# A change to a kernel

A Trainium2 kernel in raw Bass. Each change is traced through the code before it is run; then its result is given, and at the end why.

## The inputs

From the reference program:

~~~python
kernel_name = 'mk_adj_preln_d2_adj_r2_76f7c5'
~~~

The reference program's inputs, by name, type and shape:

~~~text
x: float32 [1354, 256]
adj: int32 [1354, 1354]
L0_gnn_a: float32 [512, 1]
L1_gnn_in_W: float32 [256, 256]
L1_gnn_in_b: float32 [256]
L1_gnn_out_W: float32 [256, 256]
L1_gnn_out_b: float32 [256]
L1_gnn_r_W: float32 [256, 768]
L1_gnn_r_b: float32 [256]
L1_gnn_z_W: float32 [256, 768]
L1_gnn_z_b: float32 [256]
L1_gnn_h_W: float32 [256, 768]
L1_gnn_h_b: float32 [256]
L1_gnn_o1_W: float32 [256, 256]
L1_gnn_o1_b: float32 [256]
L1_gnn_o2_W: float32 [256, 256]
L1_gnn_o2_b: float32 [256]
~~~

## The kernel

This version passes the check below.

~~~python
from contextlib import ExitStack
import concourse.bass as bass
from concourse import mybir
ALU = mybir.AluOpType
ACT = mybir.ActivationFunctionType
F32 = mybir.dt.float32
F32R = mybir.dt.float32r
I32 = mybir.dt.int32
P = 128
BANK = 512
STEPS = 5
EPS = 1e-5
NEG_BIG = 9000000000000000.0
SLOTS = 11264
Z, R, H = 0, 1, 2
def gat_ggnn_kernel(nc, x, adj, a, in_W, in_b, out_W, out_b, r_W, r_b, z_W, z_b, h_W, h_b,
                    o1_W, o1_b, o2_W, o2_b, out):
    N, DIM = x.shape
    assert DIM == 2 * P and N % 2 == 0
    NT = -(-N // P)
    LAST = N - (NT - 1) * P
    rows = [P] * (NT - 1) + [LAST]
    FT = NT - 1
    G3 = 3 * DIM
    TPC = BANK // P
    starts = list(range(0, N, BANK))
    chunks = [(c0, min(BANK, N - c0)) for c0 in starts]
    NC = len(chunks)
    LC = NC - 1
    assert NC == 3
    chunk_tiles = [[t for t in range(NT) if t * P // BANK == c] for c in range(NC)]
    early_tiles = [t for t in range(NT) if t * P // BANK < LC]
    late_tiles = chunk_tiles[LC]
    x1_dram = nc.dram_tensor("x1_scratch", (N, DIM), F32).ap()
    oT_dram = nc.dram_tensor("oT_scratch", (P, 4 * DIM), F32).ap()
    ctx = ExitStack()
    with ctx:
        base = -(-nc.sbuf_base // 32) * 32
        def place(name, shape, dtype, offset):
            words = 1
            for n in shape[1:]:
                words *= n
            offset += offset % 8
            assert base + offset + 4 * words <= nc.sbuf_usable_end, (name, offset)
            return nc.alloc_sbuf_tensor_at(name, shape, dtype, offset=base + offset, align_bytes=8), \
                offset + 4 * words
        A_rows, at = place("A_rows", [P, NT, N], F32R, 0)
        cols_at = at
        A_cols, at = place("A_cols", [P, NT, N], F32R, at)
        ident_r, at = place("ident_r", [P, P], F32R, at)
        degree_col, at = place("degree_col", [P, NT], F32, at)
        ones, at = place("ones", [P, P], F32R, at)
        beta, at = place("beta", [P, 2, 6], F32, at)
        gate_b, at = place("gate_b", [P, 6], F32, at)
        arena = at
        W_hi, at = place("W_hi", [P, 6, G3], F32R, arena)
        W_lo, at = place("W_lo", [P, 6, G3], F32R, at)
        nodes_at = at
        S_hi, lo_at = place("S_hi", [P, NT, DIM], F32R, nodes_at)
        S_lo, at = place("S_lo", [P, NT, DIM], F32R, lo_at)
        ST, at = place("ST", [P, 2, N], F32, at)
        uv_at = at
        UV_hi, at = place("UV_hi", [P, 4, BANK], F32R, at)
        UV_lo, at = place("UV_lo", [P, 4, BANK], F32R, at)
        SC_hi, at = place("SC_hi", [P, 2, BANK], F32R, at)
        SC_lo, at = place("SC_lo", [P, 2, BANK], F32R, at)
        tmp, at = place("tmp", [P, BANK], F32, at)
        degree_at = at
        DEG, at = place("DEG", [P, 2, N], F32, at)
        scores, at = place("scores", [P, 2, N], F32, arena)
        leaky_even, at = place("leaky_even", [P, N], F32, at)
        b_row, at = place("b_row", [P, N], F32, at)
        row_copy, _ = place("row_copy", [P, N], F32, at)
        centred, at = place("centred", [P, NT, DIM], F32, at)
        assert at <= nodes_at
        PT, at = place("PT", [P, 2, NT, P], F32, nodes_at)
        h, at = place("h", [P, NT, DIM], F32, lo_at)
        product, at = place("product", [P, NT, DIM], F32, nodes_at)
        W_f32, at = place("W_f32", [P, 6, G3], F32, uv_at)
        X, at = place("X", [P, NT, DIM], F32, at)
        assert at <= degree_at + 4 * N
        leaky_odd, at = place("leaky_odd", [P, N], F32, degree_at + 4 * N)
        leaky = [leaky_even, leaky_odd]
        at = uv_at - 4 * chunks[LC][1]
        stats, at = place("stats", [P, NT, 6], F32, at)
        mean_var, at = place("mean_var", [P, NT, 2], F32, at)
        std, at = place("std", [P, NT], F32, at)
        neg_mean, at = place("neg_mean", [P, NT], F32, at)
        rstd, at = place("rstd", [P, NT], F32, at)
        newton, at = place("newton", [P, NT], F32, at)
        a_col, at = place("a_col", [P, NT], F32, at)
        b_col, at = place("b_col", [P, NT], F32, at)
        row_max, at = place("row_max", [P, NT], F32, at)
        neg_max, at = place("neg_max", [P, NT], F32, at)
        row_sum, at = place("row_sum", [P, NT], F32, at)
        warm, at = place("warm", [P, 2], F32, at)
        inv_sum, at = place("inv_sum", [P, NT], F32, at)
        assert at <= uv_at
        gate_nat, at = place("gate_nat", [P, 3, 2, G3], F32, cols_at)
        gate_T, at = place("gate_T", [P, 4, G3], F32, at)
        msg_nat, at = place("msg_nat", [P, 2, 2, DIM], F32, at)
        msg_bias, at = place("msg_bias", [P, 2, DIM], F32, at)
        bias_product, at = place("bias_product", [P, 12, DIM], F32, at)
        a_bc, at = place("a_bc", [P, 2, DIM], F32, at)
        o_nat, at = place("o_nat", [P, 2, 2, DIM], F32, at)
        oT_out, at = place("oT_out", [P, 2, 2, DIM], F32, at)
        assert at <= 2 * cols_at
        o_T, at = place("o_T", [P, 2, 2, DIM], F32, 0)
        o1_bias, at = place("o1_bias", [P, 2], F32, at)
        o2_bias, at = place("o2_bias", [P, DIM], F32, at)
        x1_back, at = place("x1_back", [P, NT, DIM], F32, at)
        result, at = place("result", [P, NT, DIM], F32, at)
        assert at <= cols_at
        YT, at = place("YT", [P, 2, N], F32, cols_at)
        def f32(ap):
            return ap.bitcast(F32)
        ident = f32(ident_r[:, :])
        uvp = ctx.enter_context(nc.psum_tensor("uvp", [P, 4, BANK], F32))
        gp = ctx.enter_context(nc.psum_tensor("gp", [P, 4, BANK], F32))
        def sem(name):
            return ctx.enter_context(nc.semaphore(name))
        a_in, msg_in, bias_in, gate_b_in = sem("a_in"), sem("msg_in"), sem("bias_in"), sem("gate_b_in")
        x_in = [sem(f"x_in{q}") for q in range(NC)]
        gate_in = [sem(f"gate_in{g}") for g in range(3)]
        adj_in = [sem(f"adj_in{t}") for t in range(NT)]
        o_nat_in, oT_stored = sem("o_nat_in"), sem("oT_stored")
        x1_out, o_in, x1_in, result_out = sem("x1_out"), sem("o_in"), sem("x1_in"), sem("result_out")
        ident_ready = sem("ident_ready")
        var_ready, std_ready = sem("var_ready"), sem("std_ready")
        mean_ready, centred_ready = sem("mean_ready"), sem("centred_ready")
        b_ready, b_full, b_copied, a_ready = sem("b_ready"), sem("b_full"), sem("b_copied"), sem("a_ready")
        wt_full, wt_copied = sem("wt_full"), sem("wt_copied")
        fused_full, fused_copied = sem("fused_full"), sem("fused_copied")
        beta_ready, h_ready, late_h_ready = sem("beta_ready"), sem("h_ready"), sem("late_h_ready")
        row_summed, row_summed_odd = sem("row_summed"), sem("row_summed_odd")
        at_full, at_copied = sem("at_full"), sem("at_copied")
        leaky_ready, score_ready, prob_ready = sem("leaky_ready"), sem("score_ready"), sem("prob_ready")
        pt_full, pt_copied = sem("pt_full"), sem("pt_copied")
        att_full, x1_ready = sem("att_full"), sem("x1_ready")
        w_hi_ready, w_ready = sem("w_hi_ready"), sem("w_ready")
        ln2_ready, ln2_T_full, st_ready = (sem(n) for n in
                                                        ("ln2_ready", "ln2_T_full", "st_ready"))
        degree_full, degree_ready = sem("degree_full"), sem("degree_ready")
        uv_full, uv_hi, uv_ready = sem("uv_full"), sem("uv_hi"), sem("uv_ready")
        sc_ready = sem("sc_ready")
        r_full, r_sum, r_act, r_used, rs_ready = (sem(n) for n in
                                                  ("r_full", "r_sum", "r_act", "r_used", "rs_ready"))
        z_full, z_sum, z_act = sem("z_full"), sem("z_sum"), sem("z_act")
        h_full, h_sum, h_act = sem("h_full"), sem("h_sum"), sem("h_act")
        updated = sem("updated")
        t_full, t_hi, t_ready = sem("t_full"), sem("t_hi"), sem("t_ready")
        oT_full, oT_copied, y_full, y_ready = sem("oT_full"), sem("oT_copied"), sem("y_full"), sem("y_ready")
        r_out_full, x1b_ready, result_ready = sem("r_out_full"), sem("x1b_ready"), sem("result_ready")
        dve_done, loop_done = sem("dve_done"), sem("loop_done")
        pool_done = sem("pool_done")
        b_banks = [uvp[:, 2, :], uvp[:, 3, :], gp[:, 1, :]]
        y_banks = [uvp[:, 2, :], uvp[:, 3, :], uvp[:, 0, :], uvp[:, 1, :], gp[:, 0, :], gp[:, 1, :]]
        out_banks = [gp[:, 2, :], gp[:, 3, :], uvp[:, 2, :], uvp[:, 3, :]]
        ln2_banks = [gp[:, 0, :], gp[:, 1, :], gp[:, 2, :], uvp[:, 3, :], gp[:, 3, :], uvp[:, 0, :]]
        fills = [list(range(q, min(q + TPC, NT))) for q in range(0, NT, TPC)]
        NF = len(fills)
        H_SPLIT = 3
        block = ctx.enter_context(nc.Block())
        @block.sync
        def _(sp):
            gates = ((Z, z_W, z_b), (R, r_W, r_b), (H, h_W, h_b))
            for q in range(NC):
                t0, t1 = chunk_tiles[q][0], min(chunk_tiles[q][-1] + 1, FT)
                sp.dma_start(X[:, t0:t1, :],
                             x[t0 * P:t1 * P, :].rearrange("(t p) d -> p t d", p=P)).then_inc(x_in[q], 16)
                if q == 0:
                    sp.dma_start(a_bc[:, :, :].rearrange("p k d -> p (k d)"),
                                 a.rearrange("k o -> o k").to_broadcast([P, 2 * DIM])).then_inc(a_in, 16)
                if q == LC:
                    sp.dma_start(X[0:LAST, FT, :], x[FT * P:N, :]).then_inc(x_in[LC], 16)
                    for k, w in enumerate((in_W, out_W)):
                        sp.dma_start(msg_nat[:, k, :, :], w.rearrange("(c p) k -> p c k", p=P)).then_inc(msg_in, 16)
                g, w, _ = gates[q]
                sp.dma_start(gate_nat[:, g, :, :], w.rearrange("(c p) k -> p c k", p=P)).then_inc(gate_in[g], 16)
            for k, b in enumerate((in_b, out_b)):
                sp.dma_start(msg_bias[:, k, :], b.rearrange("(o m) -> o m", o=1).to_broadcast([P, DIM])).then_inc(bias_in, 16)
            with nc.allow_non_contiguous_dma(reason="256 biases, one to a partition"):
                for g, _, b in gates:
                    sp.dma_start(gate_b[:, 2 * g:2 * g + 2], b.rearrange("(c p) -> p c", p=P)).then_inc(gate_b_in, 16)
            for k, w in enumerate((o1_W, o2_W)):
                sp.dma_start(o_nat[:, k, :, :], w.rearrange("(c p) k -> p c k", p=P)).then_inc(o_nat_in, 16)
            sp.wait_ge(oT_copied, 2)
            sp.dma_start(oT_dram, oT_out[:, :, :, :].rearrange("p k c m -> p (k c m)")).then_inc(oT_stored, 16)
            for t in range(NT):
                sp.wait_ge(x1_ready, t + 1)
                sp.dma_start(x1_dram[t * P:t * P + rows[t], :], X[0:rows[t], t, :]).then_inc(x1_out, 16)
            sp.wait_ge(uv_full, 4 * NC * STEPS)
            sp.wait_ge(oT_stored, 16)
            sp.dma_start(o_T[:, :, :, :].rearrange("p k c m -> p (k c m)"), oT_dram).then_inc(o_in, 16)
            with nc.allow_non_contiguous_dma(reason="256 biases, one to a partition"):
                sp.dma_start(o1_bias[:, :], o1_b.rearrange("(c p) -> p c", p=P)).then_inc(o_in, 16)
            sp.dma_start(o2_bias[:, :], o2_b.rearrange("(o m) -> o m", o=1).to_broadcast([P, DIM])).then_inc(x1_in, 16)
            sp.dma_start(x1_back[:, 0:FT, :], x1_dram[0:FT * P, :].rearrange("(t p) d -> p t d", p=P)).then_inc(x1_in, 16)
            sp.dma_start(x1_back[0:LAST, FT, :], x1_dram[FT * P:N, :]).then_inc(x1_in, 16)
            n = 0
            for t in range(0, NT, 2):
                n += 1
                sp.wait_ge(result_ready, min(t + 2, NT))
                if t + 1 < FT:
                    sp.dma_start(out[t * P:(t + 2) * P, :].rearrange("(t p) d -> p t d", p=P),
                                 result[:, t:t + 2, :]).then_inc(result_out, 16)
                else:
                    sp.dma_start(out[t * P:t * P + rows[t], :], result[0:rows[t], t, :]).then_inc(result_out, 16)
                    if t + 1 < NT:
                        n += 1
                        sp.dma_start(out[FT * P:N, :], result[0:LAST, FT, :]).then_inc(result_out, 16)
            sp.wait_ge(result_out, 16 * n)
            sp.wait_ge(x1_out, 16 * NT)
        @block.gpsimd
        def _(pool):
            pool.memset(ident, 0.0).then_inc(pool_done, 1)
            pool.wait_ge(pool_done, 1)
            pool.affine_select(out=ident_r[:, :], in_=ident, compare_op=ALU.not_equal, fill=1.0,
                               base=0, pattern=[[-1, P]], channel_multiplier=1).then_inc(ident_ready, 1)
            pool.memset(f32(ones[:, :]), 1.0).then_inc(ident_ready, 1)
            pool.wait_ge(gate_in[H], 16)
            for t in range(NT):
                pool.dma_start(A_rows[0:rows[t], t, :], adj[t * P:t * P + rows[t], :]).then_inc(adj_in[t], 16)
        @block.scalar
        def _(act):
            act.wait_ge(ident_ready, 2)
            act.activation(warm[:, 0:1], f32(ones[:, 0:1]), ACT.Sqrt)
            def gate_blocks(g):
                for pair in range(3):
                    f = 3 * g + pair
                    act.wait_ge(wt_full, f + 1)
                    dst = gate_T if pair < 2 else W_f32
                    kk = 2 * pair if pair < 2 else 4
                    act.activation(dst[:, kk:kk + 2, g * DIM:(g + 1) * DIM],
                                   gp[:, f % 4, :].rearrange("p (k m) -> p k m", k=2), ACT.Copy).then_inc(wt_copied, 1)
            for c in range(NC):
                act.wait_ge(mean_ready, c + 1)
                for t in chunk_tiles[c]:
                    act.activation(centred[0:rows[t], t, :], X[0:rows[t], t, :], ACT.Relu,
                                   bias=neg_mean[0:rows[t], t:t + 1]).then_inc(centred_ready, 1)
                if c == LC:
                    act.wait_ge(var_ready, 1)
                    act.activation(std[:, :], mean_var[:, :, 1], ACT.Sqrt).then_inc(std_ready, 1)
                if c < LC:
                    gate_blocks(c)
            act.activation(warm[:, 1:2], f32(ones[:, 0:1]), ACT.Exp)
            def fused(f):
                act.wait_ge(fused_full, f + 1)
                if f < 4:
                    act.activation(W_f32[:, f, 0:BANK], uvp[:, f, :], ACT.Copy).then_inc(fused_copied, 1)
                else:
                    act.activation(W_f32[:, f - 4, BANK:G3], gp[:, f - 4, 0:G3 - BANK],
                                   ACT.Copy).then_inc(fused_copied, 1)
            def leaky_scores(t):
                if t == 1:
                    act.wait_ge(a_ready, 2)
                if t >= 2:
                    act.wait_ge(score_ready, t - 1)
                act.activation(leaky[t % 2][0:rows[t], :], b_row[0:rows[t], :], ACT.Identity,
                               bias=a_col[0:rows[t], t:t + 1]).then_inc(leaky_ready, 1)
            def scale_h(tiles):
                for t in tiles:
                    p = rows[t]
                    act.activation(h[0:p, t, :], centred[0:p, t, :], ACT.Identity,
                                   scale=rstd[0:p, t:t + 1]).then_inc(h_ready, 1)
            fused(0)
            fused(1)
            for q, tiles in enumerate(fills):
                n = min(N, (tiles[-1] + 1) * P) - tiles[0] * P
                act.wait_ge(b_full, q + 1)
                act.activation(b_row[:, tiles[0] * P:tiles[0] * P + n], b_banks[q][:, 0:n], ACT.Copy).then_inc(b_copied, 1)
            act.wait_ge(b_copied, NF)
            act.wait_ge(a_ready, 1)
            leaky_scores(0)
            gate_blocks(H)
            fused(2)
            scale_h(range(H_SPLIT))
            fused(3)
            for k in range(2):
                act.wait_ge(oT_full, k + 1)
                act.activation(oT_out[:, k, :, :], uvp[:, k, :].rearrange("p (c m) -> p c m", c=2),
                               ACT.Copy).then_inc(oT_copied, 1)
            leaky_scores(1)
            def columns(t):
                p = rows[t]
                for q, tiles in enumerate(fills):
                    act.wait_ge(at_full, NF * t + q + 1)
                    full = [k for k in tiles if k < FT]
                    last = act.activation(A_cols[:, full[0]:full[-1] + 1, t * P:t * P + p],
                                          gp[:, q, 0:len(full) * P].rearrange("p (k i) -> p k i", i=P)[:, :, 0:p],
                                          ACT.Copy)
                    if FT in tiles:
                        last = act.activation(A_cols[0:LAST, FT, t * P:t * P + p],
                                              gp[0:LAST, q, (FT - tiles[0]) * P:(FT - tiles[0]) * P + p],
                                              ACT.Copy)
                    last.then_inc(at_copied, 1)
            def probabilities(t):
                p = rows[t]
                act.wait_ge(score_ready, t + 1)
                act.activation(scores[0:p, t % 2, :], scores[0:p, t % 2, :], ACT.Exp,
                               bias=neg_max[0:p, t:t + 1],
                               accum_out=row_sum[0:p, t:t + 1]).then_inc(prob_ready, 1)
            def add_up_rows(t):
                p = rows[t]
                if t == 0:
                    act.wait_ge(h_ready, H_SPLIT)
                    act.wait_ge(late_h_ready, 1)
                else:
                    act.wait_ge(row_summed, t // 2)
                act.activation(row_copy[0:p, :], f32(A_rows[0:p, t, :]), ACT.Copy,
                               accum_out=degree_col[0:p, t:t + 1]).then_inc(row_summed, 1)
            assert NT % 2
            probabilities(0)
            for t in range(NT):
                p = rows[t]
                if t >= 2:
                    act.wait_ge(att_full, t - 1)
                for q, tiles in enumerate(fills):
                    act.wait_ge(pt_full, NF * t + q + 1)
                    full = [k for k in tiles if k < FT]
                    last = act.activation(PT[:, t % 2, full[0]:full[-1] + 1, 0:p],
                                          uvp[:, q, 0:len(full) * P].rearrange("p (k i) -> p k i", i=P)[:, :, 0:p],
                                          ACT.Copy)
                    if FT in tiles:
                        last = act.activation(PT[0:LAST, t % 2, FT, 0:p],
                                              uvp[0:LAST, q, (FT - tiles[0]) * P:(FT - tiles[0]) * P + p],
                                              ACT.Copy)
                    last.then_inc(pt_copied, 1)
                if t == 0:
                    for f in range(4, 8):
                        fused(f)
                else:
                    if t == 1:
                        act.wait_ge(beta_ready, 12)
                        act.wait_ge(oT_stored, 16)
                    columns(t - 1)
                if t + 2 < NT:
                    leaky_scores(t + 2)
                if t + 1 < NT:
                    probabilities(t + 1)
                if t % 2 and t >= 3:
                    add_up_rows(t - 3)
            add_up_rows(NT - 3)
            add_up_rows(NT - 1)
            act.wait_ge(row_summed, 1)
            act.activation(warm[:, 0:1], f32(ones[:, 0:1]), ACT.Sqrt)
            columns(NT - 1)
            act.wait_ge(var_ready, 2)
            act.activation(std[:, :], mean_var[:, :, 1], ACT.Sqrt).then_inc(std_ready, 1)
            act.wait_ge(pt_full, NF * NT)
            act.wait_ge(score_ready, NT)
            for g in range(3):
                act.activation(W_hi[:, :, g * DIM:(g + 1) * DIM], W_f32[:, :, g * DIM:(g + 1) * DIM],
                               ACT.Copy).then_inc(w_hi_ready, 1)
            for c, (c0, n) in enumerate(chunks):
                act.wait_ge(degree_full, c + 1)
                act.activation(DEG[:, 1, c0:c0 + n], uvp[:, c, 0:n], ACT.Copy).then_inc(degree_ready, 1)
            for f in range(2 * NC):
                c, m = divmod(f, 2)
                c0, n = chunks[c]
                bank = ln2_banks[f][:, 0:n]
                act.wait_ge(ln2_T_full, f + 1)
                act.activation(ST[:, m, c0:c0 + n], bank, ACT.Relu).then_inc(st_ready, 1)
            act.wait_ge(w_ready, 3)
            act.wait_ge(degree_full, 2 * NC)
            act.wait_ge(x1_out, 16 * NT)
            for c, (c0, n) in enumerate(chunks):
                act.activation(DEG[:, 0, c0:c0 + n], gp[:, c, 0:n], ACT.Copy).then_inc(degree_ready, 1)
            with act.Fori(0, STEPS) as step:
                def state_hi(k, bank, t0, count, p):
                    act.wait_ge(t_full, step * 6 + k + 1)
                    act.activation(S_hi[0:p, t0:t0 + count, :],
                                   bank[0:p, 0:count * DIM].rearrange("p (t d) -> p t d", d=DIM),
                                   ACT.Copy).then_inc(t_hi, 1)
                state_hi(0, gp[:, 2, :], late_tiles[0], len(late_tiles) - 1, P)
                state_hi(1, gp[:, 3, :], FT, 1, LAST)
                for c, (c0, n) in enumerate(chunks):
                    for b in range(4):
                        act.wait_ge(uv_full, step * 12 + 4 * c + b + 1)
                        act.activation(UV_hi[:, b, 0:n], uvp[:, b, 0:n], ACT.Copy).then_inc(uv_hi, 1)
                    for m in range(2):
                        act.wait_ge(r_sum, step * 6 + 2 * c + m + 1)
                        act.activation(gp[:, m, 0:n], gp[:, m, 0:n], ACT.Sigmoid,
                                       bias=gate_b[:, 2 * R + m:2 * R + m + 1]).then_inc(r_act, 1)
                    if c == LC:
                        for k in range(4):
                            state_hi(2 + k, uvp[:, k, :], 2 * k, 2, P)
                    for m in range(2):
                        act.wait_ge(z_sum, step * 6 + 2 * c + m + 1)
                        act.activation(gp[:, 2 + m, 0:n], gp[:, 2 + m, 0:n], ACT.Sigmoid,
                                       bias=gate_b[:, 2 * Z + m:2 * Z + m + 1]).then_inc(z_act, 1)
                    for m in range(2):
                        act.wait_ge(h_sum, step * 6 + 2 * c + m + 1)
                        act.activation(gp[:, m, 0:n], gp[:, m, 0:n], ACT.Tanh,
                                       bias=gate_b[:, 2 * H + m:2 * H + m + 1]).then_inc(h_act, 1)
            act.wait_ge(o_in, 32)
            for f in range(2 * NC):
                c, m = divmod(f, 2)
                c0, n = chunks[c]
                act.wait_ge(y_full, f + 1)
                act.activation(YT[:, m, c0:c0 + n], y_banks[f][:, 0:n], ACT.Tanh,
                               bias=o1_bias[:, m:m + 1]).then_inc(y_ready, 1)
        @block.vector
        def _(dve):
            chain = [0]
            def then(instruction):
                chain[0] += 1
                instruction.then_inc(dve_done, 1)
                dve.wait_ge(dve_done, chain[0])
            def statistics(tiles):
                for t in tiles:
                    last = dve.bn_stats(stats[0:rows[t], t, :], X[0:rows[t], t, :])
                then(last)
                for t in tiles:
                    last = dve.bn_aggr(mean_var[0:rows[t], t, :], stats[0:rows[t], t, :])
                return last
            def deviation():
                dve.tensor_scalar(mean_var[:, :, 1], mean_var[:, :, 1], EPS, None, ALU.add).then_inc(var_ready, 1)
            def reciprocal_deviation(turn):
                dve.wait_ge(std_ready, turn)
                then(dve.reciprocal(rstd[:, :], std[:, :]))
                then(dve.tensor_tensor(newton[:, :], rstd[:, :], rstd[:, :], ALU.mult))
                then(dve.tensor_tensor(newton[:, :], newton[:, :], mean_var[:, :, 1], ALU.mult))
                then(dve.tensor_scalar(newton[:, :], newton[:, :], -0.5, 1.5, ALU.mult, ALU.add))
                then(dve.tensor_tensor(rstd[:, :], rstd[:, :], newton[:, :], ALU.mult))
            def apply_a(half, col, t):
                p = rows[t]
                return dve.tensor_tensor_reduce(product[0:p, t, :], centred[0:p, t, :], a_bc[0:p, half, :], 1.0, 0.0,
                                                ALU.mult, ALU.add, col[0:p, t:t + 1])
            def normalise(t):
                p = rows[t]
                return dve.tensor_scalar(h[0:p, t, :], X[0:p, t, :], mean_var[0:p, t, 0:1], rstd[0:p, t:t + 1],
                                         ALU.subtract, ALU.mult)
            def penalty(t):
                p = rows[t]
                s = scores[0:p, t % 2, :]
                dve.wait_ge(adj_in[t], 16)
                if t >= 2:
                    dve.wait_ge(pt_full, NF * (t - 1))
                then(dve.tensor_scalar(s, f32(A_rows[0:p, t, :]), 0.0, NEG_BIG, ALU.is_le, ALU.mult))
            def score(t):
                p = rows[t]
                s = scores[0:p, t % 2, :]
                dve.wait_ge(leaky_ready, t + 1)
                then(dve.scalar_tensor_tensor(leaky[t % 2][0:p, :], leaky[t % 2][0:p, :], 0.01, leaky[t % 2][0:p, :],
                                              ALU.mult, ALU.max))
                then(dve.tensor_tensor_reduce(s, leaky[t % 2][0:p, :], s, 1.0, -3.0e38,
                                              ALU.subtract, ALU.max, row_max[0:p, t:t + 1]))
                dve.tensor_scalar(neg_max[0:p, t:t + 1], row_max[0:p, t:t + 1], -1.0, None,
                                  ALU.mult).then_inc(score_ready, 1)
            def residual(t):
                p = rows[t]
                bank = uvp[0:p, 3, 0:DIM] if t % 2 == 0 else gp[0:p, 3, 0:DIM]
                dve.wait_ge(prob_ready, t + 1)
                then(dve.reciprocal(inv_sum[0:p, t:t + 1], row_sum[0:p, t:t + 1]))
                dve.wait_ge(att_full, t + 1)
                last = dve.scalar_tensor_tensor(X[0:p, t, :], bank, inv_sum[0:p, t:t + 1], X[0:p, t, :],
                                                ALU.mult, ALU.add)
                last.then_inc(x1_ready, 1)
                dve.wait_ge(x1_ready, t + 1)
                return statistics([t])
            dve.memset(a_col[:, :], 0.0)
            dve.memset(b_col[:, :], 0.0)
            then(dve.memset(mean_var[:, :, :], 1.0))
            def apply_b(c):
                for t in chunk_tiles[c]:
                    dve.wait_ge(centred_ready, t + 1)
                    last = apply_a(1, b_col, t)
                return last
            dve.wait_ge(a_in, 16)
            for c, tiles in enumerate(chunk_tiles):
                dve.wait_ge(x_in[c], 32 if c == LC else 16)
                then(statistics(tiles))
                dve.tensor_scalar(neg_mean[:, tiles[0]:tiles[-1] + 1], mean_var[:, tiles[0]:tiles[-1] + 1, 0], -1.0,
                                  None, ALU.mult).then_inc(mean_ready, 1)
                if c == LC:
                    deviation()
                if c >= 1:
                    apply_b(c - 1)
            then(apply_b(LC))
            reciprocal_deviation(1)
            dve.tensor_tensor(b_col[:, :], b_col[:, :], rstd[:, :], ALU.mult).then_inc(b_ready, 1)
            dve.wait_ge(b_ready, 1)
            then(apply_a(0, a_col, 0))
            dve.tensor_tensor(a_col[:, 0:1], a_col[:, 0:1], rstd[:, 0:1], ALU.mult).then_inc(a_ready, 1)
            for t in range(1, NT):
                last = apply_a(0, a_col, t)
            then(last)
            dve.tensor_tensor(a_col[:, 1:NT], a_col[:, 1:NT], rstd[:, 1:NT], ALU.mult).then_inc(a_ready, 1)
            penalty(0)
            score(0)
            for t in range(H_SPLIT, NT):
                p = rows[t]
                last = dve.tensor_scalar(h[0:p, t, :], centred[0:p, t, :], rstd[0:p, t:t + 1], None, ALU.mult)
            last.then_inc(late_h_ready, 1)
            penalty(1)
            score(1)
            dve.wait_ge(bias_in, 32)
            for g in range(3):
                dve.wait_ge(gate_in[g], 16)
                for k in range(2):
                    for m in range(2):
                        i = 2 * g + m
                        dve.tensor_tensor_reduce(bias_product[:, 6 * k + i, :], gate_nat[:, g, m, k * DIM:(k + 1) * DIM],
                                                 msg_bias[:, k, :], 1.0, 0.0, ALU.mult, ALU.add,
                                                 beta[:, k, i:i + 1]).then_inc(beta_ready, 1)
            for t in range(NT):
                p = rows[t]
                if 1 <= t < NT - 1:
                    penalty(t + 1)
                    score(t + 1)
                if t >= 1:
                    residual(t - 1)
                if t >= 2 and t % 2 == 0:
                    dve.reduce_sum(degree_col[:, t - 1:t], f32(A_rows[:, t - 1, :]),
                                   mybir.AxisListType.X).then_inc(row_summed_odd, 1)
            then(residual(NT - 1))
            deviation()
            reciprocal_deviation(2)
            dve.wait_ge(att_full, NT)
            for t in range(NT):
                normalise(t).then_inc(ln2_ready, 1)
            early = len(early_tiles)
            dve.wait_ge(ln2_ready, early)
            then(dve.tensor_scalar(S_hi[:, 0:early, :], h[:, 0:early, :], 0.0, None, ALU.max))
            dve.wait_ge(ln2_T_full, 2 * LC)
            dve.scalar_tensor_tensor(S_lo[:, 0:early, :], h[:, 0:early, :], 0.0, f32(S_hi[:, 0:early, :]),
                                     ALU.max, ALU.subtract).then_inc(t_ready, 1)
            for g in range(3):
                cols = slice(g * DIM, (g + 1) * DIM)
                dve.wait_ge(w_hi_ready, g + 1)
                dve.tensor_tensor(W_lo[:, :, cols], W_f32[:, :, cols], f32(W_hi[:, :, cols]),
                                  ALU.subtract).then_inc(w_ready, 1)
            dve.wait_ge(w_ready, 3)
            dve.wait_ge(x1_out, 16 * NT)
            dve.wait_ge(st_ready, 2 * NC)
            dve.memset(tmp[0:1, 0:2], 0.0).then_inc(updated, 1)
            with dve.Fori(0, STEPS) as step:
                links = [0]
                per_step = 13 * NC
                def link(instruction):
                    links[0] += 1
                    instruction.then_inc(loop_done, 1)
                    dve.wait_ge(loop_done, step * per_step + links[0])
                def split_chunk(c):
                    c0, n = chunks[c]
                    link(dve.tensor_copy(SC_hi[:, :, 0:n], ST[:, :, c0:c0 + n]))
                    dve.tensor_tensor(SC_lo[:, :, 0:n], ST[:, :, c0:c0 + n], f32(SC_hi[:, :, 0:n]),
                                      ALU.subtract).then_inc(sc_ready, 1)
                def state_lo(k, bank, t0, count, p):
                    dve.wait_ge(t_hi, step * 6 + k + 1)
                    dve.tensor_tensor(S_lo[0:p, t0:t0 + count, :],
                                      bank[0:p, 0:count * DIM].rearrange("p (t d) -> p t d", d=DIM),
                                      f32(S_hi[0:p, t0:t0 + count, :]), ALU.subtract).then_inc(t_ready, 1)
                def add_degrees(full, sums, g, b0, c):
                    c0, n = chunks[c]
                    for m in range(2):
                        bank = gp[:, b0 + m, 0:n]
                        dve.wait_ge(full, step * 6 + 2 * c + m + 1)
                        if c == 0 and g == R and m == 0:
                            dve.wait_ge(degree_ready, 2 * NC)
                        link(dve.scalar_tensor_tensor(bank, DEG[:, 0, c0:c0 + n], beta[:, 0, 2 * g + m:2 * g + m + 1],
                                                      bank, ALU.mult, ALU.add))
                        dve.scalar_tensor_tensor(bank, DEG[:, 1, c0:c0 + n], beta[:, 1, 2 * g + m:2 * g + m + 1],
                                                 bank, ALU.mult, ALU.add).then_inc(sums, 1)
                split_chunk(0)
                state_lo(0, gp[:, 2, :], late_tiles[0], len(late_tiles) - 1, P)
                state_lo(1, gp[:, 3, :], FT, 1, LAST)
                for c, (c0, n) in enumerate(chunks):
                    for b in range(4):
                        dve.wait_ge(uv_hi, step * 12 + 4 * c + b + 1)
                        dve.tensor_tensor(UV_lo[:, b, 0:n], uvp[:, b, 0:n], f32(UV_hi[:, b, 0:n]),
                                          ALU.subtract).then_inc(uv_ready, 1)
                    add_degrees(r_full, r_sum, R, 0, c)
                    for m in range(2):
                        dve.wait_ge(r_act, step * 6 + 2 * c + m + 1)
                        if m == 1:
                            dve.wait_ge(rs_ready, step * 6 + 2 * c + 1)
                        ins = dve.tensor_tensor(tmp[:, 0:n], gp[:, m, 0:n], ST[:, m, c0:c0 + n], ALU.mult)
                        ins.then_inc(r_used, 1)
                        dve.wait_ge(r_used, step * 6 + 2 * c + m + 1)
                        link(dve.tensor_copy(SC_hi[:, m, 0:n], tmp[:, 0:n]))
                        dve.tensor_tensor(SC_lo[:, m, 0:n], tmp[:, 0:n], f32(SC_hi[:, m, 0:n]),
                                          ALU.subtract).then_inc(rs_ready, 1)
                    if c == LC:
                        for k in range(4):
                            state_lo(2 + k, uvp[:, k, :], 2 * k, 2, P)
                    add_degrees(z_full, z_sum, Z, 2, c)
                    add_degrees(h_full, h_sum, H, 0, c)
                    for m in range(2):
                        dve.wait_ge(h_act, step * 6 + 2 * c + m + 1)
                        if m == 0:
                            dve.wait_ge(rs_ready, step * 6 + 2 * c + 2)
                        else:
                            dve.wait_ge(updated, step * 6 + 2 * c + 2)
                        link(dve.tensor_tensor(tmp[:, 0:n], gp[:, m, 0:n], ST[:, m, c0:c0 + n], ALU.subtract))
                        dve.wait_ge(z_act, step * 6 + 2 * c + m + 1)
                        link(dve.tensor_tensor(tmp[:, 0:n], gp[:, 2 + m, 0:n], tmp[:, 0:n], ALU.mult))
                        dve.tensor_tensor(ST[:, m, c0:c0 + n], ST[:, m, c0:c0 + n], tmp[:, 0:n],
                                          ALU.add).then_inc(updated, 1)
                    dve.wait_ge(updated, step * 6 + 2 * c + 3)
                    if c < LC:
                        split_chunk(c + 1)
                assert links[0] == per_step
            dve.wait_ge(x1_in, 48)
            for t in range(NT):
                p = rows[t]
                last = dve.tensor_tensor(x1_back[0:p, t, :], x1_back[0:p, t, :], o2_bias[0:p, :], ALU.add)
            last.then_inc(x1b_ready, 1)
            dve.wait_ge(x1b_ready, 1)
            for t in range(NT):
                p = rows[t]
                dve.wait_ge(r_out_full, t + 1)
                dve.tensor_tensor(result[0:p, t, :], out_banks[t % 4][0:p, 0:DIM], x1_back[0:p, t, :],
                                  ALU.add).then_inc(result_ready, 1)
        @block.tensor
        def _(pe):
            pe.wait_ge(ident_ready, 2)
            def gate_blocks(g):
                pe.wait_ge(gate_in[g], 16)
                for pair in range(3):
                    f = 3 * g + pair
                    if f >= 4:
                        pe.wait_ge(wt_copied, f - 3)
                    for kk in range(2):
                        for m in range(2):
                            k0 = (2 * pair + kk) * P
                            last = pe.transpose(gp[:, f % 4, kk * DIM + m * P:kk * DIM + (m + 1) * P],
                                                gate_nat[:, g, m, k0:k0 + P], ident)
                    last.then_inc(wt_full, 1)
            def fuse(kt, bank, c0, n):
                k, half = divmod(kt, 2)
                for tt in range(2):
                    last = pe.matmul(bank[:, kt, 0:n], msg_nat[:, k, tt, half * P:(half + 1) * P],
                                     gate_T[:, 2 * k + tt, c0:c0 + n], start=(tt == 0), stop=(tt == 1))
                last.then_inc(fused_full, 1)
            assert (Z, R, H) == (0, 1, 2) and 2 * DIM == BANK
            gate_blocks(Z)
            gate_blocks(R)
            pe.wait_ge(msg_in, 32)
            pe.wait_ge(wt_copied, 6)
            fuse(0, uvp, 0, BANK)
            fuse(1, uvp, 0, BANK)
            pe.wait_ge(b_ready, 1)
            for q, tiles in enumerate(fills):
                for t in tiles:
                    p = rows[t]
                    last = pe.matmul(b_banks[q][:, (t - tiles[0]) * P:(t - tiles[0]) * P + p],
                                     b_col[0:p, t:t + 1].to_broadcast([p, P]), f32(ident_r[0:p, 0:p]),
                                     start=True, stop=True)
                last.then_inc(b_full, 1)
            gate_blocks(H)
            pe.wait_ge(b_copied, NF)
            fuse(2, uvp, 0, BANK)
            fuse(3, uvp, 0, BANK)
            pe.wait_ge(o_nat_in, 32)
            pe.wait_ge(fused_copied, 2)
            for k in range(2):
                for c in range(2):
                    for m in range(2):
                        last = pe.transpose(uvp[:, k, c * DIM + m * P:c * DIM + (m + 1) * P],
                                            o_nat[:, k, m, c * P:(c + 1) * P], ident)
                last.then_inc(oT_full, 1)
            pe.wait_ge(wt_copied, 9)
            for kt in range(4):
                fuse(kt, gp, BANK, G3 - BANK)
            def transpose_adjacency(t):
                p = rows[t]
                pe.wait_ge(adj_in[t], 16)
                for q, tiles in enumerate(fills):
                    if t >= 1:
                        pe.wait_ge(at_copied, NF * (t - 1) + q + 1)
                    else:
                        pe.wait_ge(fused_copied, 5 + q)
                    for k in tiles:
                        last = pe.transpose(gp[0:rows[k], q, (k - tiles[0]) * P:(k - tiles[0]) * P + p].bitcast(F32R),
                                            A_rows[0:p, t, k * P:k * P + rows[k]], ident_r[0:p, 0:p])
                    last.then_inc(at_full, 1)
            pe.wait_ge(fused_copied, 4)
            pe.wait_ge(oT_copied, 2)
            for t in range(NT):
                p = rows[t]
                pe.wait_ge(prob_ready, t + 1)
                for q, tiles in enumerate(fills):
                    if t >= 1:
                        pe.wait_ge(pt_copied, NF * (t - 1) + q + 1)
                    for k in tiles:
                        last = pe.transpose(uvp[0:rows[k], q, (k - tiles[0]) * P:(k - tiles[0]) * P + p],
                                            scores[0:p, t % 2, k * P:k * P + rows[k]], f32(ident_r[0:p, 0:p]))
                    last.then_inc(pt_full, 1)
                if t >= 1:
                    transpose_adjacency(t - 1)
                if t >= 2:
                    pe.wait_ge(x1_ready, t - 1)
                elif t == 1:
                    pe.wait_ge(fused_copied, 8)
                bank = uvp[0:p, 3, 0:DIM] if t % 2 == 0 else gp[0:p, 3, 0:DIM]
                for k in range(NT):
                    if k % TPC == 0:
                        pe.wait_ge(pt_copied, NF * t + k // TPC + 1)
                    if t == 0 and k < H_SPLIT:
                        pe.wait_ge(h_ready, k + 1)
                    elif t == 0:
                        pe.wait_ge(late_h_ready, 1)
                    last = pe.matmul(bank, PT[0:rows[k], t % 2, k, 0:p], h[0:rows[k], k, :],
                                     start=(k == 0), stop=(k == NT - 1))
                last.then_inc(att_full, 1)
            transpose_adjacency(NT - 1)
            for c, (c0, n) in enumerate(chunks):
                pe.wait_ge(pt_copied, NF * (NT - 1) + c + 1)
                for t in range(NT):
                    last = pe.matmul(uvp[:, c, 0:n], ones[0:rows[t], :], A_rows[0:rows[t], t, c0:c0 + n],
                                     start=(t == 0), stop=(t == NT - 1))
                last.then_inc(degree_full, 1)
            for f in range(2 * NC):
                c, m = divmod(f, 2)
                bank = ln2_banks[f]
                if f < NF:
                    pe.wait_ge(at_copied, NF * (NT - 1) + f + 1)
                elif f < 5:
                    pe.wait_ge(x1_ready, NT)
                else:
                    pe.wait_ge(degree_ready, 1)
                for t in chunk_tiles[c]:
                    p = rows[t]
                    i0 = t * P - chunks[c][0]
                    pe.wait_ge(ln2_ready, t + 1)
                    last = pe.transpose(bank[:, i0:i0 + p], h[0:p, t, m * P:(m + 1) * P], f32(ident_r[0:p, 0:p]))
                last.then_inc(ln2_T_full, 1)
            pe.wait_ge(row_summed, -(-NT // 2))
            pe.wait_ge(row_summed_odd, NT // 2)
            for q, tiles in enumerate(fills):
                pe.wait_ge(st_ready, q + 1)
                for t in tiles:
                    p = rows[t]
                    last = pe.matmul(gp[:, q, (t - tiles[0]) * P:(t - tiles[0]) * P + p],
                                     degree_col[0:p, t:t + 1].to_broadcast([p, P]), f32(ident_r[0:p, 0:p]),
                                     start=True, stop=True)
                last.then_inc(degree_full, 1)
            pe.wait_ge(st_ready, 2 * NC)
            with pe.Fori(0, STEPS) as step:
                def propagate(b, c, tiles, first, final):
                    c0, n = chunks[c]
                    m = b % 2
                    A = A_cols if b < 2 else A_rows
                    for t in tiles:
                        p = rows[t]
                        for part in (S_hi, S_lo):
                            ins = pe.matmul(uvp[:, b, 0:n], part[0:p, t, m * P:(m + 1) * P], A[0:p, t, c0:c0 + n],
                                            start=(first and t == tiles[0] and part is S_hi),
                                            stop=(final and t == tiles[-1] and part is S_lo))
                    if final:
                        ins.then_inc(uv_full, 1)
                def transpose_state(bank, tiles, column=0):
                    for i, t in enumerate(tiles):
                        p = rows[t]
                        for m in range(2):
                            ins = pe.transpose(bank[0:p, i * DIM + m * P:i * DIM + (m + 1) * P],
                                               ST[:, m, t * P:t * P + p], ident)
                    ins.then_inc(t_full, 1)
                def gate(bank, n, g, m, operands, first, final):
                    cols = slice(g * DIM + m * P, g * DIM + (m + 1) * P)
                    for i, (kt, hi, lo) in enumerate(operands):
                        for j, (w, v) in enumerate(((W_hi, hi), (W_hi, lo), (W_lo, hi))):
                            ins = pe.matmul(bank, w[:, kt, cols], v, start=(first and i == 0 and j == 0),
                                            stop=(final and i == len(operands) - 1 and j == 2))
                    return ins
                pe.wait_ge(t_ready, step * 6 + 1)
                for b in range(3):
                    propagate(b, 0, early_tiles, True, False)
                pe.wait_ge(updated, step * 6 + 1)
                pe.wait_ge(degree_ready, 2 * NC)
                transpose_state(gp[:, 2, :], late_tiles[:-1])
                transpose_state(gp[:, 3, :], late_tiles[-1:])
                propagate(3, 0, early_tiles, True, False)
                pe.wait_ge(t_ready, step * 6 + 3)
                for c, (c0, n) in enumerate(chunks):
                    for b in range(4):
                        if c == 0:
                            propagate(b, 0, late_tiles, False, True)
                        else:
                            pe.wait_ge(uv_ready, step * 12 + 4 * (c - 1) + b + 1)
                            propagate(b, c, list(range(NT)), True, True)
                    state = [(4 + k, SC_hi[:, k, 0:n], SC_lo[:, k, 0:n]) for k in range(2)]
                    message = [(k, UV_hi[:, k, 0:n], UV_lo[:, k, 0:n]) for k in range(4)]
                    pe.wait_ge(sc_ready, step * 3 + c + 1)
                    if c == 0:
                        pe.wait_ge(w_ready, 3)
                    if c > 0:
                        pe.wait_ge(updated, step * 6 + 2 * c + 1)
                    for g, b0 in ((R, 0), (Z, 2)):
                        for m in range(2):
                            gate(gp[:, b0 + m, 0:n], n, g, m, state, True, False)
                    pe.wait_ge(uv_ready, step * 12 + 4 * (c + 1))
                    for m in range(2):
                        gate(gp[:, m, 0:n], n, R, m, message, False, True).then_inc(r_full, 1)
                    if c == LC:
                        for k in range(4):
                            transpose_state(uvp[:, k, :], [2 * k, 2 * k + 1])
                    for m in range(2):
                        gate(gp[:, 2 + m, 0:n], n, Z, m, message, False, True).then_inc(z_full, 1)
                    for m in range(2):
                        pe.wait_ge(r_used, step * 6 + 2 * c + m + 1)
                        gate(gp[:, m, 0:n], n, H, m, message, True, False)
                    pe.wait_ge(rs_ready, step * 6 + 2 * c + 2)
                    for m in range(2):
                        gate(gp[:, m, 0:n], n, H, m, state, False, True).then_inc(h_full, 1)
            pe.wait_ge(o_in, 32)
            pe.wait_ge(t_ready, 6 * STEPS + 1)
            for f in range(2 * NC):
                c, m = divmod(f, 2)
                c0, n = chunks[c]
                pe.wait_ge(updated, 6 * (STEPS - 1) + 2 * c + 3)
                for k in range(2):
                    last = pe.matmul(y_banks[f][:, 0:n], o_T[:, 0, k, m * P:(m + 1) * P], ST[:, k, c0:c0 + n],
                                     start=(k == 0), stop=(k == 1))
                last.then_inc(y_full, 1)
            for t in range(NT):
                p = rows[t]
                pe.wait_ge(y_ready, 2 * (t * P // BANK) + 2)
                if t >= 4:
                    pe.wait_ge(result_ready, t - 3)
                for k in range(2):
                    last = pe.matmul(out_banks[t % 4][0:p, 0:DIM], YT[:, k, t * P:t * P + p], o_T[:, 1, k, :],
                                     start=(k == 0), stop=(k == 1))
                last.then_inc(r_out_full, 1)
_INS = ['x', 'adj', 'L0_gnn_a', 'L1_gnn_in_W', 'L1_gnn_in_b', 'L1_gnn_out_W', 'L1_gnn_out_b', 'L1_gnn_r_W',
        'L1_gnn_r_b', 'L1_gnn_z_W', 'L1_gnn_z_b', 'L1_gnn_h_W', 'L1_gnn_h_b', 'L1_gnn_o1_W', 'L1_gnn_o1_b',
        'L1_gnn_o2_W', 'L1_gnn_o2_b']
def kernel(**inputs):
    import numpy as _np
    import concourse.bacc as _bacc
    from concourse import mybir as _mybir
    from concourse.bass_utils import run_bass_kernel_spmd as _run
    nc = _bacc.Bacc("TRN2", target_bir_lowering=False, num_devices=1, dynamic_dma_scratch_size=1024)
    arrays, args = {}, []
    for name in _INS:
        a = _np.ascontiguousarray(inputs[name])
        arrays[f"in_{name}_dram"] = a
        args.append(nc.dram_tensor(f"in_{name}_dram", a.shape, _mybir.dt.from_np(a.dtype), kind="ExternalInput").ap())
    args.append(nc.dram_tensor("out_0_dram", inputs['x'].shape, _mybir.dt.float32, kind="ExternalOutput").ap())
    gat_ggnn_kernel(nc, *args)
    r = _run(nc, [arrays], core_ids=[0])
    return r.results[0]["out_0_dram"]
~~~

## The check

Each version is built for the chip and then run in the instruction-level simulator with its race detector on. The run must end, and the outputs must be finite and agree with the reference within bounds. A version can fail by a data race, a semaphore race, a deadlock, NaN or inf, wrong values, a read of memory that it has not written, or a refusal by the build. The simulator fills memory that was never written with NaN and refuses most reads of bytes that still belong to an earlier tile. The race detector takes semaphore waits and drains, with what follows from them, as order. Queue order serves between TensorE's matmuls and transposes, except in the row-tile case below; on another engine it does not order a compute instruction's write after an earlier compute instruction's read, whatever the distance. It also counts as data races, when nothing orders them, two engines on one PSUM bank and 32-partition quadrant, reads included; two matmuls from different row tiles of one tiling mode into one bank and quadrant; and two Pool instructions in which different Q7 cores both read or both write the same 16 partitions, the cores being counted from each operand's start partition. A wait on an engine's compute instruction covers its earlier compute instructions. Most reads of SBUF or PSUM bytes last written under another tensor's name are refused, padding included.

## Change 1, to the kernel above

~~~diff
--- before.py
+++ after.py
@@ -171,14 +171,14 @@
                 if q == 0:
                     sp.dma_start(a_bc[:, :, :].rearrange("p k d -> p (k d)"),
                                  a.rearrange("k o -> o k").to_broadcast([P, 2 * DIM])).then_inc(a_in, 16)
+                for k, b in enumerate((in_b, out_b)):
+                    sp.dma_start(msg_bias[:, k, :], b.rearrange("(o m) -> o m", o=1).to_broadcast([P, DIM])).then_inc(bias_in, 16)
                 if q == LC:
                     sp.dma_start(X[0:LAST, FT, :], x[FT * P:N, :]).then_inc(x_in[LC], 16)
                     for k, w in enumerate((in_W, out_W)):
                         sp.dma_start(msg_nat[:, k, :, :], w.rearrange("(c p) k -> p c k", p=P)).then_inc(msg_in, 16)
                 g, w, _ = gates[q]
                 sp.dma_start(gate_nat[:, g, :, :], w.rearrange("(c p) k -> p c k", p=P)).then_inc(gate_in[g], 16)
-            for k, b in enumerate((in_b, out_b)):
-                sp.dma_start(msg_bias[:, k, :], b.rearrange("(o m) -> o m", o=1).to_broadcast([P, DIM])).then_inc(bias_in, 16)
             with nc.allow_non_contiguous_dma(reason="256 biases, one to a partition"):
                 for g, _, b in gates:
                     sp.dma_start(gate_b[:, 2 * g:2 * g + 2], b.rearrange("(c p) -> p c", p=P)).then_inc(gate_b_in, 16)
@@ -467,8 +467,19 @@
                     dve.wait_ge(centred_ready, t + 1)
                     last = apply_a(1, b_col, t)
                 return last
+            def bias_of_gate(g):
+                dve.wait_ge(gate_in[g], 16)
+                for k in range(2):
+                    for m in range(2):
+                        i = 2 * g + m
+                        dve.tensor_tensor_reduce(bias_product[:, 6 * k + i, :], gate_nat[:, g, m, k * DIM:(k + 1) * DIM],
+                                                 msg_bias[:, k, :], 1.0, 0.0, ALU.mult, ALU.add,
+                                                 beta[:, k, i:i + 1]).then_inc(beta_ready, 1)
             dve.wait_ge(a_in, 16)
+            dve.wait_ge(bias_in, 32)
             for c, tiles in enumerate(chunk_tiles):
+                if c == 1:
+                    bias_of_gate(Z)
                 dve.wait_ge(x_in[c], 32 if c == LC else 16)
                 then(statistics(tiles))
                 dve.tensor_scalar(neg_mean[:, tiles[0]:tiles[-1] + 1], mean_var[:, tiles[0]:tiles[-1] + 1, 0], -1.0,
@@ -495,15 +506,8 @@
             last.then_inc(late_h_ready, 1)
             penalty(1)
             score(1)
-            dve.wait_ge(bias_in, 32)
-            for g in range(3):
-                dve.wait_ge(gate_in[g], 16)
-                for k in range(2):
-                    for m in range(2):
-                        i = 2 * g + m
-                        dve.tensor_tensor_reduce(bias_product[:, 6 * k + i, :], gate_nat[:, g, m, k * DIM:(k + 1) * DIM],
-                                                 msg_bias[:, k, :], 1.0, 0.0, ALU.mult, ALU.add,
-                                                 beta[:, k, i:i + 1]).then_inc(beta_ready, 1)
+            bias_of_gate(R)
+            bias_of_gate(H)
             for t in range(NT):
                 p = rows[t]
                 if 1 <= t < NT - 1:
~~~

### Trace

1. Hunks in order.
 - Sync: the `msg_bias` loop moves to after `if q == 0:`, at that `if`'s own indentation, inside `for q in range(NC)`. It touches `msg_bias` and `bias_in`.
 - Vector: `bias_of_gate(g)` is defined. `dve.wait_ge(bias_in, 32)` moves up to just after `a_in`, and `bias_of_gate(Z)` runs at `c == 1`. These touch `gate_nat`, `msg_bias`, `bias_product`, `beta`, `beta_ready`, `gate_in` and `bias_in`.
 - Vector: the block after `score(1)` becomes `bias_of_gate(R)` and `bias_of_gate(H)`. The old `bias_in` and `gate_in` waits leave that place.

2. How often does the moved DMA loop run? The line `for k, b in enumerate((in_b, out_b)):` stands level with `if q == 0:` and `if q == LC:`, so it belongs to neither. `assert NC == 3` gives q = 0, 1, 2.
 - q=0: X, `a_bc`, `msg_bias[:,0,:]`, `msg_bias[:,1,:]`, `gate_nat` Z.
 - q=1: X, both `msg_bias` halves again, `gate_nat` R.
 - q=2: X, both `msg_bias` halves a third time, the X tail, `msg_nat` twice, `gate_nat` H.
 That is six DMAs in place of two. `bias_in` ends at 96 instead of 32.

3. Are the repeated writes ordered? The write `msg_bias[:, 0, :]` of q=0 and that of q=1 cover the same 1024 bytes on each of 128 partitions. The sync stream has no wait until `sp.wait_ge(oT_copied, 2)`, well past all six. The Trainium skill's DMA page says two DMAs through one engine or queue are not ordered: a later one may finish its write while an earlier one is still writing, and only the full completion semaphore orders them. No line on sync waits for `bias_in`. Three writes of each half are thus mutually unordered. That all carry equal values does not supply an order. This is a write-write data race.

4. Do the Vector reads meet those writes too? `dve.wait_ge(bias_in, 32)` is the only wait on `bias_in`. After it, `bias_of_gate(Z)` at c=1 reads `msg_bias[:, k, :]` once `gate_in[Z]` is 16. The q=1 and q=2 writes are covered by neither count. The reads of R and H after `score(1)` wait only for `gate_in[1]` and `gate_in[2]`, which belong to other DMAs. Read-write pairs are therefore unordered as well.

5. What does the value 32 mean now? Six DMAs of 16 each can raise `bias_in`, and the same page warns that two DMAs in flight on one semaphore fill each other's count. With three or more in flight, 32 can be made of parts from the q=0 and q=1 transfers. A wait that different increments can meet is a semaphore race, so this is a second fault of the same line.

6. Would the early Vector wait block anything? Sync issues every one of those DMAs without waiting, and `gate_in[Z]` likewise. Vector then proceeds to x_in[1]; Scalar's `mean_ready` for c=1 is only later in time. No cycle forms.

7. Do the moved instructions touch bytes in use? `bias_product[:, 6*k+i, :]` has 12 separate rows; gate Z uses 0, 1, 6, 7, R uses 2, 3, 8, 9, H uses 4, 5, 10, 11. `beta[:, k, i:i+1]` are twelve separate columns. They and `gate_nat` lie at or before the `A_cols` overlay, whose first write follows `act.wait_ge(beta_ready, 12)`; twelve increments still come, 4 per gate. Tensor's transposes of `gate_nat` are reads beside reads.

8. Are the operands legal? The instruction text is unchanged: SBUF inputs of [128, 256] from partition 0, with a one-column accumulator output. `beta` is first read in the step loop, long after. The `bias_in` removal below `score(1)` leaves R and H with the earlier wait, which is sound only if `bias_in` ended at 32; step 2 shows it does not.

9. Weighing. Values would come out unchanged, since every repeat copies the same bias, so F and E are unlikely. The unordered rewrite of `msg_bias` exists on every schedule and arises as soon as sync issues the q=1 pair, while the q=0 pair is in flight. The ambiguous 32 on `bias_in` is met when Vector passes its wait, which needs completions first. The data race is expected to be reported first, the semaphore race being the runner-up.

Verdict before the run: it fails with a data race (chance of passing: 4 in 100).

### Result

The version failed with a data race.

~~~text
RaceCondition: Single-core race (core 0)
WRITE(msg_bias_94) without proper synchronization with prior op WRITE(msg_bias_94) that updates bias_in to 16, but this WRITE only waited on bias_in >= 0. Both are SDMA packets (numbered per (queue, engine) ring, over the whole run, in the order their producers registered them): prior is packets on HWDGE queue of SP (qSPDynamicHW) engines 0,1,2,3,4,5,6,7,8,9,10,11,12,13,14,15 (#2 on engine 0); current is packets on HWDGE queue of SP (qSPDynamicHW) engines 0,1,2,3,4,5,6,7,8,9,10,11,12,13,14,15 (#6 on engine 0): same ring (engine 0), but no packet from #2 up to (not including) #6 carries DMB or  [cut]
Prior Instruction I-110 :  SP DMACopy out=[dt.float32@msg_bias_94_set:[[512, 128], [1, 256]]] in=[dt.float32@in_L1_gnn_in_b_dram_set:[[0, 128], [1, 256]]] queue=qSPDynamicHW mode=Copy oob_is_err=True cce_op=AluOpType.bypass single_packet=False ant_dge_precooked=True  update:S[bias_in]+=16
Current Instruction I-114 :  SP DMACopy out=[dt.float32@msg_bias_94_set:[[512, 128], [1, 256]]] in=[dt.float32@in_L1_gnn_in_b_dram_set:[[0, 128], [1, 256]]] queue=qSPDynamicHW mode=Copy oob_is_err=True cce_op=AluOpType.bypass single_packet=False ant_dge_precooked=True  update:S[bias_in]+=16
~~~

## Trying a fix

Step 3 found this: prior I-110 (#2) and current I-114 (#6) are the q=0 and q=1 copies of `in_b` into `msg_bias[:, 0, :]`; the current one waited only for `bias_in >= 0`. The message is cut after "DMB or". Each bias copy must be issued once, at q=0.

~~~diff
--- before.py
+++ after.py
@@ -172,6 +172,6 @@
                     sp.dma_start(a_bc[:, :, :].rearrange("p k d -> p (k d)"),
                                  a.rearrange("k o -> o k").to_broadcast([P, 2 * DIM])).then_inc(a_in, 16)
-                for k, b in enumerate((in_b, out_b)):
-                    sp.dma_start(msg_bias[:, k, :], b.rearrange("(o m) -> o m", o=1).to_broadcast([P, DIM])).then_inc(bias_in, 16)
+                    for k, b in enumerate((in_b, out_b)):
+                        sp.dma_start(msg_bias[:, k, :], b.rearrange("(o m) -> o m", o=1).to_broadcast([P, DIM])).then_inc(bias_in, 16)
                 if q == LC:
                     sp.dma_start(X[0:LAST, FT, :], x[FT * P:N, :]).then_inc(x_in[LC], 16)
~~~

Under `if q == 0:` the loop issues two copies to different halves, so `bias_in` ends at 32 and `dve.wait_ge(bias_in, 32)` covers both before any gate reads them. Gate Z still runs early; its four increments plus eight keep `beta_ready` at 12, and its outputs are disjoint. Sync issues the bias and gate Z copies without waiting, so the early waits should end. A hidden fault around the moved Vector work is the small remaining risk. Chance of passing: 95 in 100.

The patched version passed the check.

The patched version was not run on a chip; its pass confirms that one copy per half removes the reported race. The patch cures the fault, adds no wait and keeps the whole change. In the try, "must be issued once, at q=0" is too strong: sync could issue the two copies once at any place before `sp.wait_ge(oT_copied, 2)`, as Vector waits for `bias_in` at 32 and sync has no earlier wait. No other printed place needs mending.

## Why change 1 failed

The message and the Trainium skill's DMA page give the rule: one ring does not order two writes; a completion wait does. Before the change the loop stood after the q loop and wrote each half once.

On a chip (not run) wrong values are unlikely. Every repeat carries equal bytes. Gate Z's reads also wait for `gate_in[Z]` at 16, whose strongly ordered increments follow the q=0 bias writes on all 16 engines.

The trace in hindsight. The forecast of the trace was right; steps 2 and 3 decided it. Step 1 is wrong about `gate_in` in "The old `bias_in` and `gate_in` waits leave that place": the waits for gates R and H still run there, inside `bias_of_gate`.

Step 4 is false in "wait only for `gate_in[1]` and `gate_in[2]`": Vector has already passed `adj_in[0]` in `penalty(0)`, and Pool issues those loads after `pool.wait_ge(gate_in[H], 16)`. By the strong ordering of semaphore writes, the R and H reads likely follow all six writes; gate Z's reads do remain beside the q=1 and q=2 writes.

Step 7 is false in "lie at or before the `A_cols` overlay": `beta` is placed after `A_cols`, `ident_r`, `degree_col` and `ones`.

The result settles the write pair. Step 5's semaphore race was not reported; the patched version, with two DMAs and 32 in all, does not have it.

To carry over. When a DMA block moves into an unrolled loop, check its indentation against the guarding `if`, count its trips, and compare the semaphore's final total with the wait; on sync's queue, repeated writes of the same bytes need a completion wait even though it is one queue.
